# A change to a kernel

A Trainium2 kernel in raw Bass. Each change is traced through the code before it is run; then its result is given, and at the end why.

## The inputs

From the reference program:

~~~python
kernel_name = 'mk_prb_d1_jaxref_r8_336b27'
_drawn_inputs = setup_inputs
def setup_inputs(seed: int=0):
    np.random.seed(seed)
    _w = jnp.asarray
    def _L0_attn_setup():
        import jax, jax.numpy as jnp
        import numpy as np
        EPS = 1e-06
        def _rmsnorm(x, scale):
            var = jnp.mean(jnp.square(x), axis=-1, keepdims=True)
            return x * jax.lax.rsqrt(var + EPS) * scale
        key = jax.random.key(seed)
        ks = jax.random.split(key, 6)
        B, S, D, H, Dh = (2, 256, 128, 16, 64)
        x = jax.random.normal(ks[0], (B, S, D), dtype=jnp.float32)
        norm_scale = jnp.ones((D,), dtype=jnp.float32)
        wq = jax.random.normal(ks[1], (D, H, Dh), dtype=jnp.float32) / np.sqrt(D)
        wk = jax.random.normal(ks[2], (D, H, Dh), dtype=jnp.float32) / np.sqrt(D)
        wv = jax.random.normal(ks[3], (D, H, Dh), dtype=jnp.float32) / np.sqrt(D)
        w_out = jax.random.normal(ks[4], (H, Dh, D), dtype=jnp.float32) / np.sqrt(H * Dh)
        b_out = jnp.zeros((D,), dtype=jnp.float32)
        return {'x': x, 'norm_scale': norm_scale, 'wq': wq, 'wk': wk, 'wv': wv, 'w_out': w_out, 'b_out': b_out}
    _L0_attn_in = _L0_attn_setup()
    def _L0_ffn_setup():
        import jax, jax.numpy as jnp
        import numpy as np
        EMB, HID, E, TOPK = (128, 512, 8, 2)
        key = jax.random.key(seed)
        ks = jax.random.split(key, 10)
        s = 0.02
        return {'x': jax.random.normal(ks[0], (4, 256, EMB), jnp.float32), 'rw1': s * jax.random.normal(ks[1], (EMB, HID), jnp.float32), 'rb1': jnp.zeros((HID,), jnp.float32), 'rw2': s * jax.random.normal(ks[2], (HID, E), jnp.float32), 'rb2': jnp.zeros((E,), jnp.float32), 'w1': s * jax.random.normal(ks[3], (E, EMB, HID), jnp.float32), 'b1': jnp.zeros((E, HID), jnp.float32), 'w2': s * jax.random.normal(ks[4], (E, HID, EMB), jnp.float32), 'b2': jnp.zeros((E, EMB), jnp.float32)}
    _L0_ffn_in = _L0_ffn_setup()
    _d = {'L0_attn_x': _L0_attn_in['x'], 'L0_attn_norm_scale': _L0_attn_in['norm_scale'], 'L0_attn_wq': _L0_attn_in['wq'], 'L0_attn_wk': _L0_attn_in['wk'], 'L0_attn_wv': _L0_attn_in['wv'], 'L0_attn_w_out': _L0_attn_in['w_out'], 'L0_attn_b_out': _L0_attn_in['b_out'], 'L0_ffn_rw1': _L0_ffn_in['rw1'], 'L0_ffn_rb1': _L0_ffn_in['rb1'], 'L0_ffn_rw2': _L0_ffn_in['rw2'], 'L0_ffn_rb2': _L0_ffn_in['rb2'], 'L0_ffn_w1': _L0_ffn_in['w1'], 'L0_ffn_b1': _L0_ffn_in['b1'], 'L0_ffn_w2': _L0_ffn_in['w2'], 'L0_ffn_b2': _L0_ffn_in['b2']}
    _x0 = _d['L0_attn_x']
    _d['L0_attn_x'] = jax.random.normal(jax.random.fold_in(jax.random.key(seed), 1), (16, 512, 128), dtype=_x0.dtype)
    del _x0
    return _d
def setup_inputs(seed=0):
    import zlib
    import numpy as np
    out = dict(_drawn_inputs(seed))
    spreads = {'L0_attn_norm_scale': (1.0, 0.2),
     'L0_attn_b_out': (0.0, 0.1),
     'L0_ffn_rb1': (0.0, 0.277),
     'L0_ffn_rb2': (0.0, 0.1),
     'L0_ffn_b1': (0.0, 0.46),
     'L0_ffn_b2': (0.0, 0.1)}
    factors = {}
    for name, (base, spread) in spreads.items():
        noise = np.random.default_rng([zlib.crc32(name.encode()), seed]).standard_normal(out[name].shape)
        drawn = base * np.exp(spread * noise) if base else spread * noise
        out[name] = jnp.asarray(drawn.astype(out[name].dtype))
    for name, factor in factors.items():
        out[name] = (out[name] * factor).astype(out[name].dtype)
    return out
~~~

## The kernel

This version passes the check below. Parts that the changes do not touch are left out, as marked.

~~~python
import itertools
from contextlib import ExitStack
import numpy as np
import concourse.bass as bass
from concourse import mybir
F32 = mybir.dt.float32
F32R = mybir.dt.float32r
I32 = mybir.dt.int32
U32 = mybir.dt.uint32
ALU = mybir.AluOpType
ACT = mybir.ActivationFunctionType
AX = mybir.AxisListType
P = 128
D = 128
S = 512
# ... lines 16 to 18 left out
QT = S // P
E = 8
HID = 512
NC = HID // P
GB = 2 * HP
GH = 4
STEPS = 8
RING = 12
PRB = 3
BIG = 1.0e30
ROW = 132
WARM = 16
WSPLIT = 24
LOADS = "id wk0 wk1 wq0 wq1 wv0 wv1 ns r10 rb1 r2 rb2 consts tri wo bo tiles bias".split()
SEMS = (["load_" + name for name in LOADS] + """
# ... lines 34 to 44 stand in the diff
class Engine:
    def __init__(self, eng):
        self.do = eng
        self.seen = {}
    def wait_ge(self, sem, value):
        if self.seen.get(sem.name, 0) < value:
            self.do.wait_ge(sem, value)
            self.seen[sem.name] = value
class Ring:
    def __init__(self):
        self.used = 0
        self.of = {}
    def take(self, use):
# ... lines 58 to 64 stand in the diff
    TIMES = 4 * UNITS
    REGION = T + S
    NT = (2 * T) // S + E - 1
    EARLY = NB // 2
    FIRST = EARLY * GB + 11
    LAST = NB - 1
    with ExitStack() as ctx:
        def sb(name, shape, dt=F32, to=ctx):
            return to.enter_context(nc.sbuf_tensor(name, shape, dt))
        xin = sb("xin", [P, 3, QT, D])
# ... lines 75 to 78 left out
        TILES = sb("TILES", [P, NT])
# ... lines 80 to 82 left out
        WO = sb("WO", [P, HP, D])
        RB2 = sb("RB2", [P, 1])
        RB1 = sb("RB1", [P, NC])
        RB1H = sb("RB1H", [P, NC])
# ... lines 87 to 90 left out
        mv = sb("mv", [P, NB, QT, 2])
        sqi = sb("sqi", [P, 2 * QT])
        sqo = sb("sqo", [P, NB, 2 * QT])
        HR = sb("HR", [P, QT, D])
        TOK = sb("TOK", [P, NB * QT], I32)
        HF = sb("HF", [P, S])
        V4 = sb("V4", [P, 2, S // 32, 2 * DH])
        QS = sb("QS", [P, 2, GH, S // 2])
        KS = sb("KS", [P, 2, GH, S])
        PR = sb("PR", [P, PRB, 2, S])
        PT = sb("PT", [P, 2, S // 32, 32 * RING])
        NM = sb("NM", [P, 4, 2])
        junk = sb("junk", [1, 4])
        RS = sb("RS", [P, 2, 2, STEPS])
        RI = sb("RI", [P, 2, 32])
        RT = sb("RT", [P, 2, 32])
        RB = sb("RB", [P, GH, S // 2])
        OT = sb("OT", [P, GH, S // 2])
        acc = sb("acc", [P, QT, D])
# ... lines 110 to 113 left out
        IDX = sb("IDX", [P, 3, 2, QT], U32)
        BIN = sb("BIN", [P, E, 16])
        BT = sb("BT", [P, 3, 16])
        IDW = sb("IDW", [P, 4, QT, 2])
        tot = sb("tot", [1, 4, E])
        toti = sb("toti", [1, 2, E], I32)
# ... lines 120 to 125 stand in the diff
            XT = sb("XT", [P, 2, S], F32R, routing)
            R1 = sb("R1", [P, 2, HID], F32R, routing)
            R2 = sb("R2", [P, NC, 32], F32, routing)
            HS = sb("HS", [P, NC, S], F32, routing)
            TH = sb("TH", [P, 2, S], F32, routing)
# ... lines 131 to 137 stand in the diff
        X2 = sb("X2", [P, 2, 2, S], F32R)
# ... lines 139 to 145 stand in the diff
        w_tab = nc.dram_tensor("w_tab", (E, P, 2 * 512), F32, kind="Internal").ap()
        b_tab = nc.dram_tensor("b_tab", (E, P, 16), F32, kind="Internal").ap()
        pairs = [ctx.enter_context(nc.psum_tensor(f"pair{i}", [P, 2, 512], F32)) for i in range(4)]
        bank = [pairs[i // 2][:, i % 2, :] for i in range(8)]
        ring = Ring()
        sem = {name: ctx.enter_context(nc.semaphore("s_" + name)) for name in SEMS}
# ... lines 152 to 154 left out
        full = [P, QT, D]
        iota8, iota72, regions = (CON[:, k, :] for k in range(3))
        def side(n, of, each=16):
            return sem[f"{n}_{of % 2}"], each * (of // 2 + 1)
# ... lines 159 to 162 left out
        def place_of(g, s):
            slot = (STEPS * g + s) % RING
            return slot, sorted((STEPS * g + k) % RING for k in range(STEPS)).index(slot)
        SLOTS = sorted([FIRST + 12 * k for k in range(NT - (UNITS - FIRST // 4 - 1))] + [4 * u + 2 for u in range(FIRST // 4 + 1, UNITS)])
        PLAN = {G: [] for G in range(TIMES + 8)}
        LATE = {G: [] for G in range(TIMES + 8)}
        PLAN[FIRST - 1].append((0, "turn"))
        for i, G in enumerate(SLOTS):
            if i + 1 < NT:
                PLAN[G].append((i + 1, "turn"))
            if i:
                PLAN[G].append((i - 1, "y"))
            PLAN[G] += [(i, "h", c) for c in range(NC)]
            LATE[G + 1] += [(i, c) for c in (2, 3)]
            if i:
                PLAN[G].append((i - 1, "back"))
        PLAN[TIMES - 1].append((NT - 1, "y"))
        PLAN[TIMES].append((NT - 1, "back"))
        ADDED = {}
        ADDS = []
        for G in range(TIMES + 8):
# ... lines 184 to 198 left out
        def _(eng):
            pe = Engine(eng)
            free = {}
            def came_free(bk):
                if bk in free:
                    pe.wait_ge(*free[bk])
            def turn(bk, rows):
                for t in range(QT):
                    m = pe.do.transpose(bank[bk][:, t * P:(t + 1) * P], rows(t), idn[:])
                return m
            def turn_h(b):
# ... lines 210 to 216 left out
                turn(bk, lambda t: HR[:, t, :]).then_inc(sem["pe_hT"])
                free[bk] = sem["dve_hf"], b + 1
            def turn_x(r):
# ... lines 220 to 223 left out
                turn(bk, lambda t: XR[:, r % 3, 0, t, 0:D]).then_inc(sem["pe_xT"])
                free[bk] = sem["dve_xTs"], r + 1
            def values(g, t):
                b, f = divmod(g, 2)
                bk = ring.take(("V", g, t))
                pe.wait_ge(sem["dve_hf"], b + 1)
# ... lines 230 to 238 left out
                free[bk] = sem["act_V"], 4 * g + t + 1
            def keys(g, c):
# ... lines 241 to 243 left out
                pe.wait_ge(sem["dve_hf"], b + 1)
                pe.wait_ge(sem[f"load_wk{f}"], 16)
                came_free(bk)
                pe.do.matmul(bank[bk], WK[:, pair], HF[:], start=True, stop=True).then_inc(sem["pe_k"])
                free[bk] = sem["act_k"], 4 * g + c + 1
            def queries(u, j):
                g, half = divmod(u, 2)
                b, f = divmod(g, 2)
                bk = ring.take(("q", u, j))
                pe.wait_ge(sem["dve_hf"], b + 1)
                pe.wait_ge(sem[f"load_wq{f}"], 16)
                came_free(bk)
                for i in range(2):
                    pair = slice((GH * f + 2 * j + i) * P, (GH * f + 2 * j + i) * P + P)
                    m = pe.do.matmul(bank[bk][:, 256 * i:256 * i + 256], WQ[:, pair], HF[:, 256 * half:256 * half + 256],
                                     start=True, stop=True)
                m.then_inc(sem["pe_q"])
                free[bk] = sem["act_q"], 2 * u + j + 1
            def scores(u, s):
# ... lines 263 to 265 left out
                pe.wait_ge(sem["act_k"], 4 * g + 4)
                pe.wait_ge(sem["act_q"], 2 * u + 2)
                pe.wait_ge(sem["act_exp"], 2 * step - 2)
# ... lines 269 to 274 left out
            def weighted(u, half):
                g = u // 2
                if half == 0:
                    pe.wait_ge(sem["dve_tr"], STEPS * u + STEPS)
                    pe.wait_ge(sem["act_V"], 4 * g + 4)
# ... lines 280 to 291 left out
                if half == 1:
                    m.then_inc(sem["pe_PV"])
                    for a in range(GH):
                        free[GH + a] = sem["dve_OT"], 2 * u + a // 2 + 1
            def project_out(u):
# ... lines 297 to 303 left out
                free[bk] = sem["dve_acc"], u + 1
            def finish(b):
# ... lines 306 to 308 left out
                turn(bk, lambda t: acc[:, t, :]).then_inc(sem["pe_oT"])
                free[bk] = sem["dve_sum"], b + 1
# ... lines 311 to 333 left out
            def router(r, c):
# ... lines 335 to 340 left out
                three(pe, bank[bk], w, m).then_inc(sem["pe_r1"])
                free[bk] = sem["act_hz"], NC * r + c + 1
            def logits(r):
                bk = ring.take(("lg", r))
                pe.wait_ge(sem["pool_hs"], NC * r + NC)
# ... lines 346 to 351 left out
                free[bk] = sem["act_lgs"], r + 1
            def turn_logits(r):
                bk = ring.take(("lgT", r))
                pe.wait_ge(sem["act_lgs"], r + 1)
                pe.wait_ge(sem["load_id"], 16)
                came_free(bk)
                turn(bk, lambda t: LG4[:, t * P:(t + 1) * P]).then_inc(sem["pe_lgT"])
                free[bk] = sem["dve_gate"], 15 * r + 1
            def place(r):
# ... lines 361 to 369 left out
                free[bk] = sem["dve_at"], r + 1
            def route(G):
# ... lines 372 to 379 left out
                if r + 1 < NB and h == 7:
                    turn_x(r + 1)
            def routing(G):
                r, h = divmod(G, 8)
                if 0 < r <= NB and h == 3:
                    place(r - 1)
                if r < NB and h == 7:
                    turn_logits(r)
            def totals():
                bk = ring.take(("cnt",))
                pe.wait_ge(sem["dve_pm"], 5 * LAST + QT)
                came_free(bk)
                pe.do.matmul(bank[bk][:, 0:E], ONES[:], PM[:, LAST % 2, QT], start=True, stop=True).then_inc(sem["pe_cnt"])
                free[bk] = sem["dve_tot"], 1
            def turn_rows(i):
                bk = ring.take(("xg", i))
                pe.wait_ge(*side("rows", i))
                came_free(bk)
                turn(bk, lambda t: XG[:, i % 2, t, 0:D]).then_inc(sem["pe_xg"])
                free[bk] = sem["dve_xl"], i + 1
            def expert_in(i, c):
                bk = ring.take(("h1", i, c))
                w = [E1[:, i % 2, k, c * P:(c + 1) * P] for k in range(2)]
                m = [X2[:, i % 2, k] for k in range(2)]
                pe.wait_ge(sem["dve_xl"], i + 1)
                pe.wait_ge(*side("e1", i))
                came_free(bk)
                three(pe, bank[bk], w, m).then_inc(sem["pe_h1"])
                free[bk] = sem["act_zz"], NC * i + c + 1
            def expert_out(i):
                bk = ring.take(("w2", i))
# ... lines 411 to 431 stand in the diff
                for i, what, *c in PLAN[G]:
                    if what == "turn":
                        turn_rows(i)
                    if what == "h":
# ... lines 436 to 443 stand in the diff
            turn_h(0)
            for c in range(GH):
                keys(0, c)
                if c % 2:
                    queries(0, c // 2)
            turn_x(0)
            for G in range(TIMES + 8):
                u, k = divmod(G, 4)
                if u < UNITS:
                    scores(u, 2 * k)
                    scores(u, 2 * k + 1)
                if k < 2 and 0 < u <= UNITS:
                    weighted(u - 1, k)
                routing(G)
# ... lines 458 to 461 left out
        BANK = ring.of
        @block.vector
        def _(eng):
# ... lines 465 to 470 left out
            def variances(r):
# ... lines 472 to 476 left out
                dve.do.tensor_scalar(sqi[:, 0:QT], mv[:, r, :, 1], 1.0, 1e-5, ALU.mult, ALU.add).then_inc(sem["dve_var"])
                dve.do.tensor_scalar(sqi[:, QT:2 * QT], mv[:, r, :, 1], 1.0 + 1e-6, 1e-11, ALU.mult,
                                     ALU.add).then_inc(sem["dve_var"])
            def first_rows():
# ... lines 481 to 483 left out
                for t in range(QT):
                    dve.do.tensor_scalar(HR[:, t], xin[:, 0, t], mv[:, 0, t, 0:1], sqo[:, 0, QT + t:QT + t + 1],
                                         ALU.subtract, ALU.mult).then_inc(sem["dve_hc"])
            def full_h(b):
# ... lines 488 to 492 left out
                dve.do.tensor_scalar(HF[:], bank[BANK["hT", b]], NS[:], None, ALU.mult).then_inc(sem["dve_hf"])
            def split_x(r):
                dve.wait_ge(sem["act_xTs"], r + 1)
                dve.wait_ge(sem["pe_r1"], NC * r)
                dve.do.tensor_tensor(XT[:, 1, :], bank[BANK["xT", r]], XT[:, 0, :], ALU.subtract).then_inc(sem["dve_xTs"])
            def maxima(g, s):
                step = STEPS * g + s
                dve.wait_ge(sem["pe_S"], step + 1)
                if step >= 4:
                    dve.wait_ge(sem["act_exp"], 2 * step - 6)
                dve.do.tensor_reduce(NM[:, step % 4], pairs[s % 2][:], AX.X, ALU.max, negate=True).then_inc(sem["dve_max"])
            def turn_probs(g, s):
                step = STEPS * g + s
                slot = place_of(g, s)[0]
                dve.wait_ge(sem["act_exp"], 2 * step + 2)
                if step >= RING:
                    dve.wait_ge(sem["pe_PV"], (step - RING) // STEPS + 1)
                dve.do.transpose(PT[:].rearrange("p c k q -> p (c k) q")[:, :, 32 * slot:32 * slot + 32],
                                 PR[:, step % PRB].rearrange("p r k -> p (r k)")).then_inc(sem["dve_tr"])
            def weighted(g):
# ... lines 513 to 516 left out
                for a in (0, 2):
                    dve.do.tensor_tensor(OT[:, a:a + 2, :], pairs[2 + a // 2][:, :, 0:256], RB[:, a:a + 2, :],
                                         ALU.mult).then_inc(sem["dve_OT"])
            def denominators(g):
                dve.wait_ge(sem["act_exp"], 16 * g + 16)
# ... lines 522 to 525 left out
                dve.do.reciprocal(RI[:, g % 2, 0:2 * STEPS], RS[:, g % 2].rearrange("p r s -> p (r s)")).then_inc(sem["dve_ri"])
# ... lines 527 to 530 left out
            def project_out(u):
# ... lines 532 to 535 left out
                if part < 2:
# ... lines 537 to 539 left out
                    dve.do.tensor_scalar(dst, ps, BO[:], None, ALU.add).then_inc(sem["dve_acc"])
                else:
                    dve.wait_ge(sem["dve_acc"], u - 1)
                    dve.do.tensor_tensor(dst, ps, dst, ALU.add).then_inc(sem["dve_acc"])
            def finish(b):
# ... lines 545 to 558 left out
                dve.do.tensor_tensor(rows, ps, rows, ALU.add).then_inc(sem["dve_sum"])
# ... lines 560 to 565 left out
            def turn_logits(r):
# ... lines 567 to 570 left out
                dve.do.tensor_reduce(LG[:], parts, AX.X, ALU.add).then_inc(sem["dve_gate"])
# ... lines 572 to 579 left out
            def best(r):
# ... lines 581 to 583 left out
                if r:
                    dve.wait_ge(sem["pe_pos"], r)
                    dve.wait_ge(sem["act_tanh"], r)
# ... lines 587 to 591 left out
                dve.do.scalar_tensor_tensor(flat(code), flat(eq), -64.0, iota72, ALU.mult, ALU.add).then_inc(sem["dve_gate"])
# ... lines 593 to 597 left out
                dve.do.scalar_tensor_tensor(flat(rest), flat(one), -BIG, flat(LG[:]), ALU.mult, ALU.add).then_inc(sem["dve_gate"])
# ... lines 599 to 604 left out
            def second_place(r):
                at = 15 * r
                dve.wait_ge(sem["dve_gate"], at + 9)
                dve.do.scalar_tensor_tensor(flat(code), flat(eq), -64.0, iota72, ALU.mult, ALU.add).then_inc(sem["dve_gate"])
                dve.wait_ge(sem["dve_gate"], at + 10)
                dve.do.tensor_reduce(i1, code, AX.X, ALU.min).then_inc(sem["dve_gate"])
            def second_mask(r):
# ... lines 612 to 615 left out
                dve.do.tensor_tensor(mask, one, two, ALU.add).then_inc(sem["dve_gate"])
                dve.wait_ge(sem["dve_gate"], at + 13)
                dve.do.tensor_tensor(gap, m0, m1, ALU.subtract).then_inc(sem["dve_gate"])
            def counts(r):
                dve.wait_ge(sem["dve_gate"], 15 * r + 13)
                for t in range(QT):
                    if t or r:
                        dve.wait_ge(sem["dve_pm"], 5 * r + t)
                    else:
                        dve.wait_ge(sem["dve_pm0"], 1)
                    if r >= 2:
                        dve.wait_ge(sem["pe_pos"], r - 1)
                    dve.do.tensor_tensor(PM[:, r % 2, t + 1], PM[:, r % 2, t], mask[:, t], ALU.add).then_inc(sem["dve_pm"])
# ... lines 629 to 633 left out
            def positions(r):
                dve.wait_ge(sem["pe_pos"], r + 1)
                dve.wait_ge(sem["load_consts"], 16)
                dve.do.tensor_tensor(flat(gt[:, 6]), bank[BANK["pos", r]][:, 0:QT * E], regions, ALU.add).then_inc(sem["dve_at"])
            def place(r):
                at, picked = gt[:, 6], gt[:, 7]
                for k in range(2):
# ... lines 641 to 643 left out
                    dve.do.tensor_tensor(picked, gt[:, 2 + k], at, ALU.mult).then_inc(sem["dve_pk"])
# ... lines 645 to 647 left out
                    dve.do.tensor_reduce(gm[:, 6 + k], picked, AX.X, ALU.add).then_inc(sem["dve_row"])
# ... lines 649 to 652 left out
                    dve.wait_ge(sem["act_tanh"], r + 1)
                    dve.wait_ge(sem["pool_spare"], 1)
                    dve.do.tensor_scalar(XR[:, r % 3, k, :, D + 1], gm[:, 5], 0.5 - k, 0.5, ALU.mult,
                                         ALU.add).then_inc(sem["dve_wt"])
# ... lines 657 to 692 left out
            def totals():
# ... lines 694 to 696 left out
                ex, st, j = (tix[:, k] for k in range(3))
# ... lines 698 to 700 left out
                dve.do.tensor_copy(cnt, bank[BANK[("cnt",)]][lane, 0:E]).then_inc(sem["dve_tot"])
                dve.wait_ge(sem["dve_tot"], 1)
                dve.do.tensor_tensor(REG[:, 2 * NT:2 * NT + E], cnt, regions[lane, 0:E], ALU.add).then_inc(sem["dve_tot"])
                dve.wait_ge(sem["dve_tot"], 2)
                dve.do.tensor_scalar(toti[:, 0], cnt, float(S - 1), None, ALU.add).then_inc(sem["dve_tot"])
# ... lines 706 to 710 left out
                dve.do.tensor_tensor_scan(end, ONES[lane, 0:E], nt, 0.0, ALU.mult, ALU.add).then_inc(sem["dve_tot"])
                dve.wait_ge(sem["dve_tot"], 6)
                dve.do.tensor_tensor(cmp, i.unsqueeze(2).to_broadcast(wide_e), end.unsqueeze(1).to_broadcast(wide_e),
                                     ALU.is_gt).then_inc(sem["dve_tot"])
                dve.wait_ge(sem["dve_tot"], 7)
                dve.do.tensor_reduce(ex, cmp, AX.X, ALU.add).then_inc(sem["dve_tot"])
                dve.wait_ge(sem["dve_tot"], 8)
                dve.do.tensor_tensor(cmp, cmp, end.unsqueeze(1).to_broadcast(wide_e), ALU.mult).then_inc(sem["dve_tot"])
# ... lines 719 to 723 left out
                dve.do.tensor_scalar(j, j, float(S), -float(S), ALU.mult, ALU.add).then_inc(sem["dve_tot"])
                dve.wait_ge(sem["dve_tot"], 12)
                dve.do.scalar_tensor_tensor(REG[:, NT:2 * NT], ex, float(REGION), j, ALU.mult, ALU.add).then_inc(sem["dve_tot"])
                dve.wait_ge(sem["dve_tot"], 13)
                dve.do.tensor_scalar(REG[:, 0:NT], ex, float(E - 1), None, ALU.min).then_inc(sem["dve_tot"])
            def rows_low(i):
                dve.wait_ge(sem["act_xh"], i + 1)
                dve.wait_ge(sem["pe_h1"], NC * (i - 1))
                dve.do.tensor_tensor(X2[:, i % 2, 1], bank[BANK["xg", i]], X2[:, i % 2, 0], ALU.subtract).then_inc(sem["dve_xl"])
            def halves(i, c):
                n = i * NC + c
                dve.wait_ge(sem["act_zt"], n + 1)
                dve.wait_ge(sem["act_zz"], n + 1)
# ... lines 737 to 747 stand in the diff
                    totals()
# ... lines 749 to 760 stand in the diff
            dve.do.memset(PR[:, 2, 1, :], 1.0).then_inc(sem["dve_ones"])
            moments(0, range(QT))
            variances(0)
            first_rows()
            full_h(0)
            dve.wait_ge(sem["load_rb1"], 16)
            dve.do.tensor_scalar(RB1H[:], RB1[:], 0.5, None, ALU.mult).then_inc(sem["dve_rb1h"])
            dve.do.memset(PM[:, 0, 0], 0.0).then_inc(sem["dve_pm0"])
            split_x(0)
            for G in range(TIMES + 8):
                u, k = divmod(G, 4)
                if k == 0 and 0 < u <= UNITS:
                    denominators(u - 1)
# ... lines 774 to 781 stand in the diff
                attending(G)
                between(G)
                for i, c in LATE[G]:
                    halves(i, c)
                if u < UNITS:
                    turn_probs(u, 2 * k)
                    turn_probs(u, 2 * k + 1)
                route(G)
                if k == 2 and 0 < u <= UNITS:
# ... lines 791 to 793 left out
        def _(eng):
            act = Engine(eng)
            def weight_high(name, src, dst, c, scale):
                s = slice(c * 512, (c + 1) * 512)
                act.wait_ge(sem[f"load_{name}{c}"], 16)
                act.do.mul(dst[:, 0, s], src[:, s], scale).then_inc(sem["act_whi"])
            def keys(g, c):
                act.wait_ge(sem["pe_k"], 4 * g + c + 1)
                if g >= 2:
                    act.wait_ge(sem["pe_S"], 2 * STEPS * (g - 1))
                act.do.copy(KS[:, g % 2, c, :], bank[BANK["k", g, c]]).then_inc(sem["act_k"])
            def queries(u, j):
                act.wait_ge(sem["pe_q"], 2 * u + j + 1)
                if u >= 2:
                    act.wait_ge(sem["pe_S"], STEPS * (u - 1))
                act.do.mul(QS[:, u % 2, 2 * j:2 * j + 2, :].rearrange("p a q -> p (a q)"), bank[BANK["q", u, j]], DH ** -0.5).then_inc(sem["act_q"])
            def turn_x(r):
                act.wait_ge(sem["pe_xT"], r + 1)
                act.wait_ge(sem["pe_r1"], NC * r)
                act.do.copy(XT[:, 0, :], bank[BANK["xT", r]]).then_inc(sem["act_xTs"])
            def probs(g, s):
                step = STEPS * g + s
# ... lines 816 to 823 left out
                for r in range(2):
                    act.do.activation(PR[:, step % PRB, r, :], bank[2 * (s % 2) + r], ACT.Exp, bias=NM[:, step % 4, r:r + 1],
                                      accum_out=RS[:, g % 2, r, at:at + 1]).then_inc(sem["act_exp"])
            def values(g, t):
# ... lines 828 to 830 left out
                act.do.copy(V4[:, g % 2, 4 * t:4 * t + 4, :].rearrange("p k e -> p (k e)"), bank[BANK["V", g, t]]).then_inc(sem["act_V"])
            def logits(r):
                act.wait_ge(sem["pe_lg"], r + 1)
                act.wait_ge(sem["load_rb2"], 16)
                act.wait_ge(sem["pe_lgT"], r)
                act.do.activation(LG4[:], bank[BANK["lg", r]], ACT.Identity, bias=RB2[:], scale=0.5).then_inc(sem["act_lgs"])
# ... lines 837 to 845 stand in the diff
                    keys(g, first + 1)
                    values(g, first)
                    values(g, first + 1)
                if G < 2:
                    values(0, 2 * G)
                    values(0, 2 * G + 1)
            def router(r, c):
                ps = bank[BANK["r1", r, c]]
                act.wait_ge(sem["pe_r1"], NC * r + c + 1)
                act.wait_ge(sem["dve_rb1h"], 1)
                if c >= 2 or r:
                    act.wait_ge(sem["pool_hs"], NC * r + c - 1)
                act.do.activation(TH[:, c % 2, :], ps, ACT.Tanh, bias=RB1H[:, c:c + 1], scale=0.5).then_inc(sem["act_th"])
                act.wait_ge(sem["load_rb1"], 16)
                act.wait_ge(sem["pe_lg"], r)
                act.do.activation(HS[:, c, :], ps, ACT.Identity, bias=RB1[:, c:c + 1]).then_inc(sem["act_hz"])
            def second(r):
                act.wait_ge(sem["dve_gate"], 15 * r + 14)
                act.do.activation(gm[:, 5], gm[:, 4], ACT.Tanh, scale=0.5).then_inc(sem["act_tanh"])
            def route(G):
                r, h = divmod(G, 8)
                if r >= NB:
# ... lines 868 to 873 left out
                if r + 1 < NB and h == 7:
                    turn_x(r + 1)
            def split_raw(n):
# ... lines 877 to 879 left out
                act.do.copy(SPL[:, n % 2, 0], RAW[:, n % 2]).then_inc(sem["act_shi"])
            def splitting(G):
                n, ph = divmod(G - WSPLIT, 2)
                if ph == 0 and 0 <= n - 1 < E:
                    split_raw(n - 1)
            def rows_high(i):
                act.wait_ge(sem["pe_xg"], i + 1)
# ... lines 887 to 893 stand in the diff
                act.wait_ge(sem["pe_h1"], n + 1)
                act.wait_ge(*biases(i))
                if n >= 2:
                    act.wait_ge(sem["dve_s"], n - 1)
                act.do.activation(ZT[:, n % 2], ps, ACT.Tanh, bias=BT[:, i % 3, 8 + c:9 + c], scale=0.5).then_inc(sem["act_zt"])
# ... lines 899 to 918 stand in the diff
                keys(0, c)
                if c % 2:
                    queries(0, c // 2)
            weight_high("r1", r1_s, R1, 0, 1.0)
            turn_x(0)
            for G in range(TIMES + 8):
# ... lines 925 to 930 stand in the diff
                attending(G)
                splitting(G)
                route(G)
                experts(G)
        @block.gpsimd
        def _(eng):
# ... lines 937 to 941 left out
            def weight_low_part(src, dst, c, rank):
                s = slice(c * 512, (c + 1) * 512)
                pool.wait_ge(sem["act_whi"], rank)
                pool.do.tensor_tensor(dst[:, 1, s], src[:, s], dst[:, 0, s], ALU.subtract).then_inc(sem["pool_wlo"])
            def attention_rows(b):
                mean = mv[:, b, :, 0:1].to_broadcast(full)
                rr = sqo[:, b, QT:2 * QT].unsqueeze(2).to_broadcast(full)
# ... lines 949 to 954 left out
                pool.do.tensor_tensor(HR[:], HR[:], rr, ALU.mult).then_inc(sem["pool_hr"])
            def routed_rows(r):
                mean = mv[:, r, :, 0:1].to_broadcast(full)
                rx = sqo[:, r, 0:QT].unsqueeze(2).to_broadcast(full)
                a, c = (XR[:, r % 3, k, :, 0:D] for k in range(2))
# ... lines 960 to 967 left out
                pool.do.tensor_tensor(a, c, rx, ALU.mult).then_inc(sem["pool_xr"])
                pool.wait_ge(sem["pool_xr"], 2 * r + 1)
                pool.do.tensor_tensor(c, c, rx, ALU.mult).then_inc(sem["pool_xr"])
# ... lines 971 to 974 left out
            def finish(b):
                if EARLY <= b < LAST:
                    for t in range(QT):
# ... lines 978 to 980 left out
                        pool.do.indirect_dma_start(
                            out, bass.IndirectOffsetOnAxis(ap=TOK[:, b * QT + t:b * QT + t + 1].bitcast(U32), axis=0),
                            xin[:, b % 3, t, :], None, compute_op=ALU.add).then_inc(sem["sadd"], 16)
# ... lines 984 to 991 left out
            def attending(G):
# ... lines 993 to 995 left out
                if h == (1 if b else 7) and b + 1 < NB:
                    attention_rows(b + 1)
            def router(r, c):
                pool.wait_ge(sem["act_th"], NC * r + c + 1)
                pool.wait_ge(sem["act_hz"], NC * r + c + 1)
                pool.do.tensor_tensor(TH[:, c % 2, :], TH[:, c % 2, :], HS[:, c, :], ALU.mult).then_inc(sem["pool_tz"])
                pool.wait_ge(sem["pool_tz"], NC * r + c + 1)
                pool.do.tensor_tensor(HS[:, c, :], HS[:, c, :], TH[:, c % 2, :], ALU.add).then_inc(sem["pool_hs"])
            def scatter(r, part, behind):
                for (k, t), start in zip(list(itertools.product(range(2), range(QT)))[part], behind):
                    pool.wait_ge(sem["dve_gate"], 15 * r + 15)
                    pool.wait_ge(sem["pool_tok"], 2 * r + 2)
                    pool.wait_ge(sem["pool_xr"], 2 * r + 2)
                    if start:
                        pool.wait_ge(sem["dve_max"], start)
                    pool.do.indirect_dma_start(
                        slots, bass.IndirectOffsetOnAxis(ap=IDX[:, r % 3, k, t:t + 1], axis=0), XR[:, r % 3, k, t, :],
# ... lines 1013 to 1020 stand in the diff
                    router(r, 2 * h - 4)
                    router(r, 2 * h - 3)
                if r + 1 < NB:
                    if h == 6:
                        power(r + 1)
                        routed_rows(r + 1)
                if r and h in (6, 7):
                    scatter(r - 1, slice(4 * h - 24, 4 * h - 20), [2 * G + 1] * 4)
            def splitting(G):
                n, ph = divmod(G - WSPLIT, 2)
                if ph == 0 and 0 <= n - 1 < E:
                    n -= 1
                    pool.wait_ge(sem["act_shi"], n + 1)
# ... lines 1034 to 1037 left out
            def notes(i):
# ... lines 1039 to 1041 left out
                pool.do.tensor_copy(IDW[:, i % 4], XG[:, i % 2, :, D:D + 2]).then_inc(sem["pool_idw"])
            def add_rows(i, start):
                pool.wait_ge(sem["dve_ys"], i + 1)
# ... lines 1045 to 1047 left out
                for t in range(QT):
                    pool.do.indirect_dma_start(
                        out, bass.IndirectOffsetOnAxis(ap=IDW[:, i % 4, t, 0:1].bitcast(U32), axis=0), YS[:, i % 2, t, :], None,
                        compute_op=ALU.add).then_inc(sem["sadd"], 16)
            def experts(G):
                if G % 4 == 2 and G > 2:
                    for i, what, *c in PLAN[G - 3]:
# ... lines 1055 to 1063 left out
            pool.do.memset(XR[:].rearrange("p a k t d -> p (a k t) d")[:, :, D:ROW], 0.0).then_inc(sem["pool_spare"])
            routed_rows(0)
            weight_low_part(r1_s, R1, 0, 1)
            pool.do.memset(PAD[:], 0.0).then_inc(sem["pool_pad0"])
            pool.wait_ge(sem["pool_pad0"], 1)
            pool.do.iota(PAD[:, :, D:D + 1].bitcast(I32), [[P, QT], [0, 1]], base=T, channel_multiplier=1).then_inc(sem["pool_pad"])
            pool.do.iota(TOK[:], [[P, NB * QT]], base=0, channel_multiplier=1).then_inc(sem["pool_TOK"])
            for G in range(TIMES + 8):
                attending(G)
                if G == 10:
                    pool.wait_ge(sem["load_bias"], 16)
                    pool.do.tensor_scalar(BIN[:, :, 8:16], BIN[:, :, 0:8], 0.5, None, ALU.mult).then_inc(sem["pool_bhalf"])
# ... lines 1076 to 1079 left out
        def _(eng):
# ... lines 1081 to 1097 left out
            def spread(u):
# ... lines 1099 to 1102 left out
                for c in range(4):
                    sp.do.dma_start(l_rows[u % 2][c], RT[32 * c:32 * c + 2 * STEPS, u % 2]).then_inc(done, 16)
# ... lines 1105 to 1107 left out
                for r in range(2):
                    sp.do.dma_start(RB[DH * r:DH * r + DH], l_rows[u % 2][:, STEPS * r:STEPS * r + STEPS].rearrange("c s q -> c (s q)")
                                    .unsqueeze(0).to_broadcast([DH, GH, S // 2])).then_inc(sem[f"RB_{u % 2}"], 16)
# ... lines 1111 to 1121 left out
            def starting(G):
# ... lines 1123 to 1126 left out
                if G == 13:
                    sp.wait_ge(sem["pool_pad0"], 1)
                    sp.do.dma_start(out[T:T + S].rearrange("(t p) d -> p t d", p=P), PAD[:, :, 0:D]).then_inc(sem["spare_out"], 16)
                if 14 <= G < 14 + E - 1:
                    k = G - 14
                    sp.wait_ge(sem["pool_pad"], 1)
                    sp.do.dma_start(slots[E * REGION + k * S:E * REGION + (k + 1) * S].rearrange("(t p) d -> p t d", p=P),
                                    PAD[:]).then_inc(sem["pads"], 16)
                if G == 22:
                    sp.do.dma_start(out[EARLY * S:T], x[EARLY * S:T]).then_inc(sem["base"], 16)
            def splitting(G):
                n, ph = divmod(G - WSPLIT, 2)
                if ph == 0 and 0 <= n < E:
                    src = w1[:, n * 512:(n + 1) * 512]
# ... lines 1141 to 1151 left out
            def pads(ex):
# ... lines 1153 to 1155 left out
                r = sp.do.value_load(REG[:, 2 * NT + ex:2 * NT + ex + 1], min_val=0, max_val=E * REGION - S)
                sp.do.dma_start(slots[bass.ds(r, S)].rearrange("(t p) d -> p t d", p=P), PAD[:]).then_inc(sem["pads"], 16)
            def fetch_rows(i):
                sp.wait_ge(sem["pads"], 16 * (2 * E - 1))
                if i >= 2:
                    sp.wait_ge(sem["pe_xg"], i - 1)
                    sp.wait_ge(sem["pool_idw"], i - 1)
                row = sp.do.value_load(REG[:, NT + i:NT + i + 1], min_val=0, max_val=E * REGION + (E - 2) * S)
                sp.do.dma_start(XG[:, i % 2], slots[bass.ds(row, S)].rearrange("(t p) d -> p t d", p=P)).then_inc(sem[f"rows_{i % 2}"], 16)
# ... lines 1165 to 1167 left out
                scattered()
            def fetch_in(i):
                routed()
                sp.wait_ge(*side("tab", E - 1))
                sp.wait_ge(*side("tab", E - 2))
                sp.wait_ge(sem["b_tab"], 16)
# ... lines 1174 to 1184 stand in the diff
                    sp.wait_ge(sem["pe_w2"], i - 1)
                ex = sp.do.value_load(REG[:, i:i + 1], min_val=0, max_val=E - 1)
                sp.do.dma_start(E2[:, i % 2], w2[bass.ds(ex, 1)].rearrange("a p c -> p (a c)")).then_inc(sem[f"e2_{i % 2}"], 16)
            def counting(G):
                k = G - 8 * NB
                if 4 <= k < 8:
# ... lines 1191 to 1197 left out
            def experts(G):
                for i, what, *c in PLAN[G]:
                    if what == "h" and c[0] == 0:
                        if i + 1 < NT:
                            fetch_in(i + 1)
                        fetch_out(i)
                        if i + 2 < NT:
# ... lines 1205 to 1207 left out
            load("id", idn[:], ident)
            for c in range(2):
                cols = slice(c * 512, (c + 1) * 512)
                load(f"wk{c}", WK[:, cols], wk[:, cols])
                load(f"wq{c}", WQ[:, cols], wq[:, cols])
                if c == 0:
                    load("ns", NS[:], ns)
                load(f"wv{c}", WV[:, cols], wv[:, cols])
            load("r10", r1_s, rw1)
            load_q(1)
            load("rb1", RB1[:], rb1)
# ... lines 1219 to 1227 left out
            load("bias", BIN[:, :, 0:8], bias.rearrange("e p c -> p e c"))
            for G in range(TIMES + 8):
                u, k = divmod(G, 4)
                if k == 0 and 0 < u <= UNITS:
# ... lines 1232 to 1242 left out
                if r < NB and h == 6:
                    sp.wait_ge(sem["dve_max"], 2 * G + 1)
                    load_q(r + 2)
            for k in range(2):
                sp.wait_ge(sem[f"rrow_{k}"], 64 * (UNITS // 2))
# ... lines 1248 to 1255 left out
            sp.wait_ge(sem["sadd"], ADDED[ADDS[-1][0]])
def arrange(a):
    f = np.ascontiguousarray
    x = a["L0_attn_x"]
    T = x.shape[0] * x.shape[1]
    nt = (2 * T) // S + E - 1
# ... lines 1262 to 1268 stand in the diff
        "wk": f(a["L0_attn_wk"].reshape(D, H * DH)),
        "wv": f(a["L0_attn_wv"].reshape(D, H * DH)),
        "wout": f(a["L0_attn_w_out"].reshape(HP, P, D).transpose(1, 0, 2).reshape(P, HP * D)),
        "ns": f(a["L0_attn_norm_scale"].reshape(D, 1)),
        "bout": f(a["L0_attn_b_out"].reshape(D, 1)),
        "rw1": f(a["L0_ffn_rw1"]),
        "rb1": f(a["L0_ffn_rb1"].reshape(NC, P).T),
        "rw2": f(np.pad(a["L0_ffn_rw2"].reshape(NC, P, E).transpose(1, 0, 2), ((0, 0), (0, 0), (0, 32 - E))).reshape(P, NC * 32)),
# ... lines 1277 to 1283 stand in the diff
    }
def kernel(**inputs):
    import concourse.bacc as _bacc
    from concourse.bass_utils import run_bass_kernel_spmd as _run
    shape = inputs["L0_attn_x"].shape
    arrays = arrange({k: np.asarray(v) for k, v in inputs.items()})
    nc = _bacc.Bacc("TRN2", target_bir_lowering=False, num_devices=1)
    args = [nc.dram_tensor(f"in_{n}", v.shape, F32, kind="ExternalInput").ap() for n, v in arrays.items()]
    args.append(nc.dram_tensor("out_0", (shape[0] * shape[1] + S, D), F32, kind="ExternalOutput").ap())
    block_kernel(nc, *args)
    r = _run(nc, [{f"in_{n}": v for n, v in arrays.items()}], core_ids=[0])
    return np.asarray(r.results[0]["out_0"])[:shape[0] * shape[1]].reshape(shape)
~~~

## The check

Each version is built for the chip and then run in the instruction-level simulator with its race detector on. The run must end, and the outputs must be finite and agree with the reference within bounds. A version can fail by a data race, a semaphore race, a deadlock, NaN or inf, wrong values, a read of memory that it has not written, or a refusal by the build. The simulator fills memory that was never written with NaN and refuses most reads of bytes that still belong to an earlier tile. The race detector takes semaphore waits and drains, with what follows from them, as order. Queue order serves between TensorE's matmuls and transposes, except in the row-tile case below; on another engine it does not order a compute instruction's write after an earlier compute instruction's read, whatever the distance. It also counts as data races, when nothing orders them, two engines on one PSUM bank and 32-partition quadrant, reads included; two matmuls from different row tiles of one tiling mode into one bank and quadrant; and two Pool instructions in which different Q7 cores both read or both write the same 16 partitions, the cores being counted from each operand's start partition. A wait on an engine's compute instruction covers its earlier compute instructions. Most reads of SBUF or PSUM bytes last written under another tensor's name are refused, padding included.

## Change 1, to the kernel above

~~~diff
--- before.py
+++ after.py
@@ -34,11 +34,11 @@
     x_0 x_1 x_2 xq_0 xq_1 raw_0 raw_1 tab_0 tab_1 b_tab spare_out pads base rrow_0 rrow_1 RB_0 RB_1 st_0 st_1 st_2 again
     rows_0 rows_1 e1_0 e1_1 e2_0 e2_1 bt_0 bt_1 bt_2 sadd sc_0 sc_1 sc_2
     pe_warm pe_hT pe_V pe_k pe_q pe_S pe_PV pe_OP pe_oT pe_xT pe_r1 pe_lg pe_lgT pe_pos pe_cnt pe_xg pe_h1
-    pe_w2 pe_yT
+    pe_w2
     dve_junk dve_one dve_ri0 dve_ones dve_bn dve_mv dve_var dve_hc dve_xTs dve_max dve_tr
     dve_OT dve_ri dve_rt dve_acc dve_sum dve_gate dve_pm dve_at dve_pk dve_row dve_to dve_wt dve_tot
-    dve_xl dve_s dve_ys dve_rb1h dve_pm0 dve_hf
-    act_whi act_xTs act_V act_k act_q act_exp act_th act_hz act_tanh act_shi act_xh act_lgs act_zt act_zz act_ye
+    dve_xl dve_s dve_y dve_ys dve_rb1h dve_pm0 dve_hf
+    act_whi act_xTs act_V act_k act_q act_exp act_th act_hz act_tanh act_shi act_xh act_lgs act_zt act_zz
     pool_half pool_pow pool_wlo pool_slo pool_hc pool_hr pool_xc pool_xr pool_tok pool_spare pool_tz pool_hs pool_bhalf
     pool_pad0 pool_pad pool_TOK pool_idw
 """.split())
@@ -58,7 +58,7 @@
         self.of[use] = GH + self.used % GH
         self.used += 1
         return self.of[use]
-def block_kernel(nc, x, wq, wk, wv, wout, ns, bout, rw1, rb1, rw2, rb2, w1, w2, bias, ident, tri, consts, out):
+def block_kernel(nc, x, wq, wk, wv, wout, ns, bout, rw1, rb1, rw2, rb2, w1, w2, bias, brows, ident, tri, consts, out):
     T = x.shape[0]
     NB = T // S
     UNITS = 4 * NB
@@ -120,6 +120,7 @@
         tix = sb("tix", [1, 3, NT])
         tic = sb("tic", [1, NT, E])
         REG = sb("REG", [1, 2 * NT + E], I32)
+        PAD = sb("PAD", [P, QT, ROW])
         with ExitStack() as routing:
             XQ = sb("XQ", [P, 2, QT, D], F32, routing)
             XR = sb("XR", [P, 3, 2, QT, ROW], F32, routing)
@@ -131,7 +132,6 @@
             LG4 = sb("LG4", [P, S], F32, routing)
             RAW = sb("RAW", [P, 2, 512], F32, routing)
             SPL = sb("SPL", [P, 2, 2, 512], F32R, routing)
-            PAD = sb("PAD", [P, QT, ROW], F32, routing)
         E1 = sb("E1", [P, 2, 2, 512], F32R)
         E2 = sb("E2", [P, 2, 512])
         XG = sb("XG", [P, 2, QT, ROW])
@@ -139,7 +139,7 @@
         HH = sb("HH", [P, 2, NC, S])
         ZZ = sb("ZZ", [P, 4, S])
         ZT = sb("ZT", [P, 2, S])
-        YT = sb("YT", [P, S])
+        B2 = sb("B2", [P, 3, D])
         YS = sb("YS", [P, 2, QT, D])
         l_rows = nc.dram_tensor("l_rows", (2, GH, 2 * STEPS, 32), F32, kind="Internal").ap()
         slots = nc.dram_tensor("slots", (E * REGION + (E - 1) * S, ROW), F32, kind="Internal").ap()
@@ -411,21 +411,12 @@
                 pe.wait_ge(sem["dve_s"], NC * i + NC)
                 pe.wait_ge(*side("e2", i))
                 came_free(bk)
-                for c in range(NC):
-                    m = pe.do.matmul(bank[bk], E2[:, i % 2, c * P:(c + 1) * P], HH[:, i % 2, c], start=(c == 0), stop=(c == NC - 1))
+                for t in range(QT):
+                    for c in range(NC):
+                        m = pe.do.matmul(bank[bk][:, t * P:(t + 1) * P], HH[:, i % 2, c, t * P:(t + 1) * P],
+                                         E2[:, i % 2, c * P:(c + 1) * P], start=(c == 0), stop=(c == NC - 1))
                 m.then_inc(sem["pe_w2"])
-                free[bk] = sem["act_ye"], i + 1
-            def give_back(i):
-                if i == NT - 1:
-                    bk = 0
-                    ring.of["yT", i] = 0
-                    pe.wait_ge(sem["act_exp"], 2 * STEPS * UNITS)
-                else:
-                    bk = ring.take(("yT", i))
-                    came_free(bk)
-                pe.wait_ge(sem["act_ye"], i + 1)
-                turn(bk, lambda t: YT[:, t * P:(t + 1) * P]).then_inc(sem["pe_yT"])
-                free[bk] = sem["dve_ys"], i + 1
+                free[bk] = sem["dve_y"], i + 1
             def experts(G):
                 if G == EARLY * GB + 3:
                     totals()
@@ -436,8 +427,6 @@
                         expert_in(i, c[0])
                     if what == "y":
                         expert_out(i)
-                    if what == "back":
-                        give_back(i)
             pe.wait_ge(sem["dve_ones"], 1)
             for k in range(WARM):
                 pe.do.matmul(bank[3][:, 0:256], PR[:, 2, 1, 0:P], PR[:, 2, 1, 0:256], start=True, stop=True).then_inc(sem["pe_warm"])
@@ -737,11 +726,15 @@
                 dve.wait_ge(sem["pe_w2"], i - 1)
                 dve.do.scalar_tensor_tensor(HH[:, i % 2, c], ZT[:, n % 2], 1.0, ZZ[:, n % 4], ALU.add, ALU.mult).then_inc(sem["dve_s"])
             def give_back(i):
-                dve.wait_ge(sem["pe_yT"], i + 1)
-                dve.wait_ge(sem["pool_idw"], i + 1)
+                dve.wait_ge(sem["pe_w2"], i + 1)
+                dve.wait_ge(sem[f"bt_{i % 3}"], 32 * (i // 3 + 1))
                 if i >= 2:
                     dve.wait_ge(sem["sadd"], ADDED["sadd", i - 2])
-                dve.do.tensor_tensor(YS[:, i % 2], bank[BANK["yT", i]].rearrange("p (t d) -> p t d", t=QT),
+                dve.do.scalar_tensor_tensor(YS[:, i % 2], bank[BANK["w2", i]].rearrange("p (t d) -> p t d", t=QT), 0.5,
+                                            B2[:, i % 3].unsqueeze(1).to_broadcast(full), ALU.mult, ALU.add).then_inc(sem["dve_y"])
+                dve.wait_ge(sem["dve_y"], i + 1)
+                dve.wait_ge(sem["pool_idw"], i + 1)
+                dve.do.tensor_tensor(YS[:, i % 2], YS[:, i % 2],
                                      IDW[:, i % 4, :, 1:2].to_broadcast(full), ALU.mult).then_inc(sem["dve_ys"])
             def experts(G):
                 if G == EARLY * GB + 3:
@@ -749,12 +742,10 @@
                 for i, what, *c in PLAN[G]:
                     if what == "turn":
                         rows_low(i)
+                    if what == "y":
+                        give_back(i)
                     if what == "h" and c[0] < 2:
                         halves(i, c[0])
-            def returning(G):
-                for i, what, *c in PLAN[G]:
-                    if what == "back":
-                        give_back(i)
             dve.do.memset(junk[:], 0.5).then_inc(sem["dve_junk"])
             dve.do.memset(ONES[:], 1.0).then_inc(sem["dve_one"])
             dve.do.memset(RI[:], 0.0).then_inc(sem["dve_ri0"])
@@ -774,8 +765,6 @@
                 turned(G)
                 if k == 2 and 0 < u <= UNITS:
                     weighted(u - 1)
-                if G:
-                    returning(G - 1)
                 if u < UNITS:
                     maxima(u, 2 * k)
                     maxima(u, 2 * k + 1)
@@ -837,9 +826,6 @@
             def attending(G):
                 b, h = divmod(G, GB)
                 u, k = divmod(G, 4)
-                if k == 2 and u + 1 < UNITS:
-                    queries(u + 1, 0)
-                    queries(u + 1, 1)
                 g, first = u // 2 + 1, u % 2 * 2
                 if k == 3 and g < 2 * NB:
                     keys(g, first)
@@ -887,7 +873,7 @@
                 act.wait_ge(sem["pe_h1"], NC * (i - 1))
                 act.do.copy(X2[:, i % 2, 0], bank[BANK["xg", i]]).then_inc(sem["act_xh"])
             def biases(i):
-                return sem[f"bt_{i % 3}"], 16 * (i // 3 + 1)
+                return sem[f"bt_{i % 3}"], 32 * (i // 3 + 1)
             def expert_in(i, c):
                 n = i * NC + c
                 ps = bank[BANK["h1", i, c]]
@@ -899,20 +885,12 @@
                 if n >= 4:
                     act.wait_ge(sem["dve_s"], n - 3)
                 act.do.activation(ZZ[:, n % 4], ps, ACT.Identity, bias=BT[:, i % 3, c:c + 1]).then_inc(sem["act_zz"])
-            def expert_out(i):
-                act.wait_ge(sem["pe_w2"], i + 1)
-                act.wait_ge(*biases(i))
-                act.wait_ge(sem["pe_yT"], i)
-                act.do.activation(YT[:], bank[BANK["w2", i]], ACT.Identity, bias=BT[:, i % 3, NC:NC + 1],
-                                  scale=0.5).then_inc(sem["act_ye"])
             def experts(G):
                 for i, what, *c in PLAN[G]:
                     if what == "turn":
                         rows_high(i)
                     if what == "h":
                         expert_in(i, c[0])
-                    if what == "y":
-                        expert_out(i)
             act.wait_ge(sem["dve_junk"], 1)
             act.do.activation(junk[:, 1:2], junk[:, 0:1], ACT.Exp)
             for c in range(GH):
@@ -925,6 +903,9 @@
                 u, k = divmod(G, 4)
                 if u < UNITS:
                     probs(u, 2 * k)
+                    if k == 2 and u + 1 < UNITS:
+                        queries(u + 1, 0)
+                        queries(u + 1, 1)
                     probs(u, 2 * k + 1)
                 if G % 8 == 3 and 0 < G // 8 <= NB:
                     second(G // 8 - 1)
@@ -1013,8 +994,8 @@
                         None).then_inc(sem[f"sc_{r % 3}"], 16)
             def route(G):
                 r, h = divmod(G, 8)
-                if r == NB and h == 6:
-                    scatter(r - 1, slice(0, 8), [2 * G + 1] * 8)
+                if r == NB and h == 4:
+                    scatter(r - 1, slice(0, 8), [0] * 8)
                 if r >= NB:
                     return
                 if h in (2, 3):
@@ -1174,11 +1155,13 @@
                 if i >= 2:
                     sp.wait_ge(sem["pe_h1"], NC * (i - 1))
                 if i >= 3:
-                    sp.wait_ge(sem["act_ye"], i - 2)
+                    sp.wait_ge(sem["act_zz"], NC * (i - 2))
+                    sp.wait_ge(sem["dve_y"], i - 2)
                 ex = sp.do.value_load(REG[:, i:i + 1], min_val=0, max_val=E - 1)
                 sp.do.dma_start(E1[:, i % 2].rearrange("p a c -> p (a c)").bitcast(F32),
                                 w_tab[bass.ds(ex, 1)].rearrange("a p c -> p (a c)")).then_inc(sem[f"e1_{i % 2}"], 16)
                 sp.do.dma_start(BT[:, i % 3], b_tab[bass.ds(ex, 1)].rearrange("a p c -> p (a c)")).then_inc(sem[f"bt_{i % 3}"], 16)
+                sp.do.dma_start(B2[:, i % 3], brows[bass.ds(ex, 1)].to_broadcast([P, D])).then_inc(sem[f"bt_{i % 3}"], 16)
             def fetch_out(i):
                 routed()
                 if i >= 2:
@@ -1262,7 +1245,6 @@
     lane = np.tile(np.arange(E, dtype=np.float32), QT)
     consts = np.concatenate([lane, lane + 64, lane * (T + S), np.arange(1, nt + 1, dtype=np.float32)])
     b1 = a["L0_ffn_b1"].reshape(E, NC, P).transpose(0, 2, 1)
-    b2 = a["L0_ffn_b2"].reshape(E, P, 1)
     return {
         "x": f(x.reshape(-1, D)),
         "wq": f(a["L0_attn_wq"].reshape(D, H * DH)),
@@ -1277,7 +1259,8 @@
         "rb2": f(np.pad(a["L0_ffn_rb2"].reshape(E, 1), ((0, P - E), (0, 0)))),
         "w1": f(a["L0_ffn_w1"].transpose(1, 0, 2).reshape(D, E * HID)),
         "w2": f(a["L0_ffn_w2"].reshape(E, NC, P, D).transpose(0, 2, 1, 3).reshape(E, P, NC * D)),
-        "bias": f(np.concatenate([b1, b2, np.zeros((E, P, 3), np.float32)], 2)),
+        "bias": f(np.concatenate([b1, np.zeros((E, P, 4), np.float32)], 2)),
+        "brows": f(a["L0_ffn_b2"].reshape(E, D)),
         "ident": np.eye(P, dtype=np.float32),
         "tri": np.triu(np.ones((P, P), np.float32), 1),
         "consts": f(np.tile(consts, (P, 1))),
~~~

### Trace

1. The hunks in order.
 - SEMS drops `pe_yT` and `act_ye` and gains `dve_y`.
 - The signature gains `brows`.
 - `PAD` leaves the `routing` stack for the permanent area.
 - `YT` becomes `B2` `[P, 3, D]`.
 - PE `expert_out` swaps operands and frees its bank on `dve_y`; PE `give_back` goes.
 - DVE `give_back` now has two instructions, of which the first reads the w2 bank, and moves from `returning(G - 1)` to `experts(G)`.
 - ACT `expert_out` goes; `queries` move between the two `probs`; `bt` waits count 32.
 - The last Pool scatter moves from h 6 to h 4, with `start` 0.
 - SP `fetch_in` gains a `B2` load and new waits.
 - `arrange` splits the bias.

2. Constants: T = 8192, NB = 16, UNITS = 64, TIMES = 256, NT = 39, GB = 16 (1024 columns make HP = 8), FIRST = 139. SLOTS joins 139, 151, ..., 247 with 142, 146, ..., 254, giving 10 + 29 = 39. Neighbours such as 150 and 151 are one step apart.

3. SBUF overlay. Without `PAD`, the routing tensors take 4096 + 12672 + 4096 + 4096 + 512 + 8192 + 4096 + 2048 + 4096 + 8192 = 52096 bytes. The expert tensors before `B2` take 8192 + 4096 + 4224 + 8192 + 16384 + 8192 + 4096 = 53376. If the stack reuses the space, `B2` starts above every routing tensor, and its early DMA touches nothing live. `PAD`, which once reached 54208, can no longer meet `ZT` or `YT`. The net growth is 2112 - 512 = 1600 bytes; the total cannot be formed from the printed lines.

4. The new matmul. `HH[:, i % 2, c, t*P:(t+1)*P]` is stationary (hidden by tokens) and `E2[:, i % 2, c*P:(c+1)*P]` moving (hidden by D). The product is tokens by D at columns 128t. Do four `start=True` groups in one bank damage each other? The Trainium skill's PSUM page says the first-matmul flag clears bits, not data, and group t is complete before t+1 opens, so earlier columns keep their sums. Both operands are F32 and 512 columns fill one bank.

5. Arithmetic. `halves` makes (tanh + 1) * z, twice the silu. The new op gives 0.5 * psum + b2, and the next multiplies by the weight in `IDW`, matching the old order. `B2[:, i % 3].unsqueeze(1).to_broadcast(full)` has the output's `[P, QT, D]`. One input is PSUM and one SBUF, which VectorE may take. The in-place second op waits `dve_y` at i + 1, closing the same-engine read after write.

6. `B2` and `BT` loads share `bt_{i%3}`. For item 0 both add 16 and every wait asks for 32, so neither half can satisfy it. For item 3, `fetch_in` first waits `act_zz` at 4 and `dve_y` at 1: item 0's readers are done, and those readers had waited for 32. The next target is 64. For item 38 the wait is `32 * 13` on `bt_2`. Rounds cannot mix. `brows[bass.ds(ex, 1)]` is `[1, D]` broadcast over 128 partitions as a DMA source, and a source may repeat. The dict order `w2, bias, brows, ident` matches the signature.

7. Could DVE block itself? The item at 150 has its chunks 2 and 3 in LATE[151], and its "y" is in PLAN[151]. PE waits `dve_s` at NC * i + NC, while DVE `give_back` waits `pe_w2`. LATE is printed before `turn_probs` and `route`; the call of `experts(G)` is not printed. In the printed span only `between` or the omitted lines after `route` can hold it. The three omitted lines there leave room for a body, this call and the next decorator, which puts it after LATE. On that reading the halves come first. The last case is the same: LATE[255] feeds item 38's "y" at 255.

8. Bank order within a slot: PE takes xg, w2, h1 0 to 3 from four banks. h1 2 reuses xg's bank after `dve_xl`; h1 3 reuses w2's bank after `dve_y`. DVE runs turn, y, then halves 0 and 1, so `dve_y` does not depend on h1 3. Neither a deadlock nor an unordered bank reuse appears here.

9. `give_back` also waits `pool_idw` and `ADDED["sadd", i - 2]`. Item i is given back at SLOTS[i+1], whereas the back of i - 2 stands in SLOTS[i-1], two slots earlier. With 151 and 158 as those slots, the printed Pool loop reaches 151 at G = 154, whose maxima precede DVE's wait in 158. The bodies of `notes` and the Pool handling of the other slots are left out; the counts themselves are unchanged.

10. ACT `queries(u + 1)` between `probs` at k = 2. `probs(2k + 1)` now waits on `pe_q`. Do PE's queries need DVE work behind `turn_probs(2k + 1)`? The `scores` waits `2 * step - 2` reach only exps of step - 2 and earlier, and the QS wait is on unit u - 1. A bank four takes back freed late in the same DVE iteration would be needed for a cycle. The h1 frees are no new danger, because ACT already ran queries before `experts`. PE's call order is left out, so this stays possible but unsupported.

11. The early scatter. For r = 15 at G = 132, Pool waits `dve_gate` at 240, `pool_tok` and `pool_xr`; the `dve_max` wait is gone. It reads IDX and the `D + 1` column written under `dve_wt`. Does `dve_gate` cover that? Working back from the printed waits: second place gives 10 and 11, `mask` is 13 (`counts` waits for 13), `gap` 14 (`second` waits for 14). Number 15 stands after `gap`, in an omitted line. Scatter's wait for exactly 15, beyond every other printed consumer's number, fits a signal at the end of `place`, and a wait covers earlier instructions of that engine. The old value 2G + 1 equally fits pacing, since the code tests `if start`. The deciding line is omitted.

12. Removed waits: `YT` reuse and `act_ye` vanish with their buffer. `YS` reuse keeps the `sadd` wait, HH and E2 reuse keep `pe_w2`, and `dve_ys` still gates `add_rows`.

13. No printed line gives a failure. The riskiest new access is the last scatter's read of `XR` and IDX, closed if `dve_gate` 240 is the last instruction of `place`; next is the moved `queries` order. The forecast is a pass, with a data race as the main alternative.

Verdict before the run: it passes the check (chance of passing: 73 in 100).

### Result

The version passed the check. It also gave the right result on a Trainium2 chip.

## Why change 1 passed

A near version failed with a data race:

~~~text
RaceCondition: Single-core race (core 0)
READ(PAD) without proper synchronization with prior op WRITE(B2) that updates s_bt_0 to 32, but this READ only waited on s_bt_0 >= 0. Both are SDMA packets (numbered per (queue, engine) ring, over the whole run, in the order their producers registered them): prior is packets on HWDGE queue of SP (qSPDynamicHW) engines 0,1,2,3,4,5,6,7,8,9,10,11,12,13,14,15 (#281 on engine 0); current is packets on HWDGE queue of SP (qSPDynamicHW) engines 0,1,2,3,4,5,6,7,8,9,10,11,12,13,14,15 (#282 on engine 0): same ring (engine 0), but no packet from #281 up to (not including) #282 carries DMB, and a bit on th [cut]
[cut]
~~~

From that version to this one:

~~~diff
--- before.py
+++ after.py
@@ -121,4 +121,5 @@
         tic = sb("tic", [1, NT, E])
         REG = sb("REG", [1, 2 * NT + E], I32)
+        PAD = sb("PAD", [P, QT, ROW])
         with ExitStack() as routing:
             XQ = sb("XQ", [P, 2, QT, D], F32, routing)
@@ -132,5 +133,4 @@
             RAW = sb("RAW", [P, 2, 512], F32, routing)
             SPL = sb("SPL", [P, 2, 2, 512], F32R, routing)
-            PAD = sb("PAD", [P, QT, ROW], F32, routing)
         E1 = sb("E1", [P, 2, 2, 512], F32R)
         E2 = sb("E2", [P, 2, 512])
~~~

The easiest place to break was the bytes of `B2`. The tensors after the `routing` stack reuse its space. `E1` to `ZT` take 53376 bytes per partition, so `B2` spans 53376 to 54912. The other routing tensors total 52096. With `PAD` as the last routing tensor it spans 52096 to 54208, and 832 bytes are shared. `B2`'s first slot, 53376 to 53888, lies wholly inside them.

`fetch_in` fills that slot by DMA with no printed wait on `pads`. The near version reports exactly this: a READ of `PAD` after the WRITE of `B2` that takes `s_bt_0` to 32, both on SP's queue. The reader is likely the DMA out of `PAD[:]` in `pads(ex)`; the message does not quote the line. The rule, in the message and on the skill's DMA page, is that sharing a queue or engine does not order a DMA's read after an earlier DMA's write.

Here `PAD = sb("PAD", [P, QT, ROW])` stands before `with ExitStack() as routing`, so `B2` meets no routing bytes. In the earlier passing kernel `YT` overlaid `PAD`, but ACT wrote it behind `pe_w2`, which follows rows fetched after `sem["pads"], 16 * (2 * E - 1)`, or 240.

The trace in hindsight. The forecast was right. Step 3 decided it, and its totals recount: 52096, 53376 and 54208. Step 7 is false at "only `between` or the omitted lines after `route` can hold it": the bodies of `turned(G)` and `attending(G)` are not printed either. Its order of `experts(G)` after LATE was a guess. Step 9 on the Pool slots, step 10 on PE's call order and step 11 on `dve_gate` 240 rested on left-out lines. The run settles that none of these doubts breaks this run. Step 13 ranked the scatter as riskiest; the near version failed instead on the `PAD` bytes, which step 3 had found closed in this version.

To carry over. When a buffer written by an engine late in the kernel becomes one filled by an early DMA, add up the bytes of the reused stack and find which tensor lies under it. Then look whether the new write is issued after that tensor's last DMA read, best behind a semaphore wait on it: a shared DMA queue does not order a read after an earlier write, and orders nothing between packets on different DMA engines.
